# A change to a kernel

A Trainium2 kernel in raw Bass. Each change is traced through the code before it is run; then its result is given, and at the end why.

## The inputs

From the reference program:

~~~python
kernel_name = 'mk_gps_d2_gnn_r16_cf0e25'
~~~

The reference program's inputs, by name, type and shape:

~~~text
x: float32 [3125, 256]
src: int32 [100000]
dst: int32 [100000]
edge_weight: float32 [100000]
L0_gnn_eps: float32 [1]
L0_gnn_W1: float32 [256, 512]
L0_gnn_b1: float32 [512]
L0_gnn_W2: float32 [512, 256]
L0_gnn_b2: float32 [256]
L0_gnn_gamma: float32 [256]
L0_gnn_beta: float32 [256]
L0_mix_t: float32 [4]
L0_mix_w_qkv: float32 [256, 384]
L0_mix_mem_kv: float32 [2, 4, 32, 4]
L0_mix_w_out: float32 [128, 256]
L0_mix_b_out: float32 [256]
L0_mix_g_out: float32 [256]
L0_mix_g_pre: float32 [256]
L0_ffn_Wg: float32 [8, 256]
L0_ffn_bg: float32 [8]
L0_ffn_W1: float32 [8, 1024, 256]
L0_ffn_b1: float32 [8, 1024]
L0_ffn_W2: float32 [8, 256, 1024]
L0_ffn_b2: float32 [8, 256]
L1_gnn_W1: float32 [256, 256]
L1_gnn_b1: float32 [256]
L1_gnn_W2: float32 [256, 256]
L1_gnn_b2: float32 [256]
L1_mix_w_qkv: float32 [1536, 256]
L1_mix_w_out: float32 [256, 512]
L1_mix_b_out: float32 [256]
L1_ffn_Wr: float32 [256, 8]
L1_ffn_W1s: float32 [256, 1024]
L1_ffn_b1s: float32 [1024]
L1_ffn_W2s: float32 [1024, 256]
L1_ffn_b2s: float32 [256]
L1_ffn_W1p: float32 [8, 256, 1024]
L1_ffn_b1p: float32 [8, 1024]
L1_ffn_W2p: float32 [8, 1024, 256]
L1_ffn_b2p: float32 [8, 256]
~~~

## The kernel

This version passes the check below. Parts that the changes do not touch are left out, as marked.

~~~python
from contextlib import ExitStack
import concourse.bass as bass
from concourse import mybir
F32 = mybir.dt.float32
I32 = mybir.dt.int32
U32 = mybir.dt.uint32
ALU = mybir.AluOpType
ACT = mybir.ActivationFunctionType
AX = mybir.AxisListType.X
N = 3125
D = 256
T = 25
NP = T * 128
LAST = N - (T - 1) * 128
LANES = 8
SETS = 7
STEPS = 14
ET = SETS * LANES * STEPS
BANDS = 5
BW = NP // BANDS
CW = BW // 2
BLK = NP * 128
ZEROED = (0, 1, 2, 2, 3, 4, 4)
READY = (1, 2, 4, 5, 6)
NSLOT = 32
TS = 256
HID = 1024
P1 = 2 * HID + 8
P2 = 8 * D + D
ENGINES = ("pe", "dve", "act", "pool", "sp")
def flat(waits):
    out = []
    for w in waits:
        if isinstance(w, list):
            out += flat(w)
        elif w is not None:
            out.append(w)
    return out
class Plan:
    def __init__(self, sem):
        self.sem = sem
        self.q = {e: [] for e in ENGINES}
        self.count = {}
        self.handles = {}
    def bump(self, name, by):
        if name not in self.handles:
            self.handles[name] = self.sem(name)
        self.count[name] = self.count.get(name, 0) + by
        return (name, self.count[name])
    def do(self, en, fn, *waits, inc=True):
        tok = self.bump("s_" + en, 1) if inc else None
        self.q[en].append((flat(waits), fn, "s_" + en if inc else None, 1))
        return tok
    def dma(self, en, slot, out, in_, *waits, **kw):
        tok = self.bump("d_" + slot, 16)
        self.q[en].append((flat(waits), lambda e: e.dma_start(out, in_, **kw), "d_" + slot, 16))
        return tok
    def raw_dma(self, en, slot, fn, *waits):
        tok = self.bump("d_" + slot, 16)
        self.q[en].append((flat(waits), fn, "d_" + slot, 16))
        return tok
    def code(self, en, fn, *waits):
        self.q[en].append((flat(waits), fn, None, 0))
# ... lines 64 to 77 left out
    def __init__(self, bufs):
        self.bufs = bufs
        self.free = [[] for _ in bufs]
        self.held = [False] * len(bufs)
        self.i = -1
    def take(self):
        n = len(self.bufs)
        self.i = next(i % n for i in range(self.i + 1, self.i + 1 + n) if not self.held[i % n])
        self.held[self.i] = True
        return self.i, self.bufs[self.i], self.free[self.i]
    def give(self, i, *toks):
        self.held[i] = False
        self.free[i] = list(toks)
    def after(self, *toks):
        for f in self.free:
            f += flat(toks)
    def last(self):
        return flat(self.free)
def gps_kernel(nc, a, out):
    ctx = ExitStack()
    with ctx:
        def sb(name, shape, dt=F32):
            return ctx.enter_context(nc.sbuf_tensor(name, shape, dt))
        def dram(name, shape):
            return nc.dram_tensor(name, shape, F32, kind="Internal").ap()
        P = Plan(lambda name: ctx.enter_context(nc.semaphore(name)))
        do, dma = P.do, P.dma
        A = dram("adj", (NP * NP + LANES * 128, 2))
        YS = dram("ys", (NSLOT * TS, D))
        YO = dram("yo", (NSLOT * TS, D))
        X = sb("X", [128, T, D])
        XN = sb("XN", [128, T, D])
        XT = sb("XT", [128, 2, NP])
        H = sb("H", [128, 2, NP])
        WB = sb("WB", [128, 2 * (P1 + P2)])
        W1B = [WB[:, i * P1:(i + 1) * P1] for i in range(2)]
        W2B = [WB[:, 2 * P1 + i * P2:2 * P1 + (i + 1) * P2] for i in range(2)]
        ABUF = [WB[:, i * 2 * BW:(i + 1) * 2 * BW] for i in range(6)]
        DR = sb("DR", [128, NP])
        R1 = sb("R1", [128, 2, 8 * TS])
        SC = sb("SC", [128, 4, 512])
        CB = sb("CB", [128, 128 * 4 + 8 + 1 + 32 + 10 + 2])
        ident, tri = CB[:, 0:128], CB[:, 128:256]
        mask32, mask64 = CB[:, 256:384], CB[:, 384:512]
        iota8, vmask, starts = CB[:, 512:520], CB[:, 520:521], CB[:, 521:553]
        order, order2, spare = CB[:, 553:554], CB[:, 554:555], CB[:, 555:563]
        below, above = CB[:, 563:564], CB[:, 564:565]
        ones = sb("ones", [128, 128])
        wa = sb("wa", [128, 2048])
        wb_ = sb("wb_", [128, 2048])
        w1 = wa[:, 0:1024].rearrange("p (c n) -> p c n", c=2)
        w2 = wa[:, 1024:2048].rearrange("p (c n) -> p c n", c=4)
        wkv = wa[:, :].rearrange("p (c n) -> p c n", c=2)
        gw = wb_[:, 0:768].rearrange("p (c n) -> p c n", c=2)
        wo0 = wb_[:, 768:1024]
        wq = wb_[:, 0:1024].rearrange("p (c n) -> p c n", c=4)
        wo1 = wb_[:, 1024:2048].rearrange("p (c n) -> p c n", c=4)
        wg = [sb(f"wg{i}", [128, 2, 8]) for i in range(2)]
        gc = [sb(f"gc{i}", [128, 2, D]) for i in range(2)]
        cols = sb("cols", [128, 20])
        b1c, b2c, gac, bec = cols[:, 0:4], cols[:, 4:6], cols[:, 6:8], cols[:, 8:10]
        gprec, gb1, gb2, epsc = cols[:, 10:12], cols[:, 12:14], cols[:, 14:16], cols[:, 16:17]
        rows = sb("rows", [128, 3 * D + 8])
        bout0, gout0, bout1 = rows[:, 0:D], rows[:, D:2 * D], rows[:, 2 * D:3 * D]
        bg = rows[:, 3 * D:3 * D + 8]
        small = sb("small", [128, 1000])
        bankt = [ctx.enter_context(nc.psum_tensor(f"bank{i}", [128, 512], F32)) for i in range(8)]
        B = Ring([b[:, :] for b in bankt])
        edge = H[:, :, :].rearrange("p c n -> p (c n)")
        keyf = edge[:, 0:ET]
        dstf = edge[:, ET:2 * ET + 1]
        ewf = edge[:, 2 * ET + 1:3 * ET + 1]
        srcf = edge[:, NP:NP + ET]
        srci = edge[:, NP + ET:NP + 2 * ET].bitcast(I32)
        dsti = edge[:, NP + 2 * ET:NP + 3 * ET].bitcast(I32)
        wc = DR[:, 0:3 * ET].rearrange("p (t c) -> p t c", c=3)
        keyi = SC[:, 2:4, :].rearrange("p a n -> p (a n)")[:, 0:ET].bitcast(I32)
        SW = 2 * LANES * STEPS
        vals = [edge[:, o:o + SW] for o in (NP + 3 * BW, 3 * BW + SW, 3 * BW, NP + 4 * BW + SW, NP + 4 * BW, 4 * BW + SW, 4 * BW)]
        flagi = sb("flagi", [1, 1], I32)
        t_edge = [dma("act", "e0", srci, a["src"]), dma("act", "e1", dsti, a["dst"]),
                  dma("act", "e2", ewf, a["ew"])]
        t_cb = dma("act", "cb", CB[:, :], a["consts"])
        tz = do("dve", lambda e: e.memset(X[:, T - 1, :], 0.0))
        zero = R1[:, 0, :]
        diag = R1[:, 1, 1792:2048]
        t_zero = do("dve", lambda e: e.memset(zero, 0.0))
        t_x = [dma("act", "x0", X[:, 0:T - 1, :], a["x"][0:(T - 1) * 128, :].rearrange("(t p) d -> p t d", p=128)),
               dma("act", "x1", X[0:LAST, T - 1, :], a["x"][(T - 1) * 128:N, :], tz)]
        def cload(name, dst, src):
            return dma("act", name, dst, src)
# ... lines 169 to 189 left out
        td0 = do("dve", lambda e: e.memset(diag, 0.0))
        t_diag = do("dve", lambda e: e.tensor_copy(diag.rearrange("p (n k) -> p n k", k=2)[:, :, 0], ident), td0, t_cb)
        zt = []
        def fill(view, src):
            zt.append(dma("sp", f"z{len(zt) % 8}", view, src, t_zero, t_diag, zt[-8] if len(zt) >= 8 else None))
        t_band = []
        for b in range(T):
            c0 = b * BLK
            for r0, r1 in [(r, min(r + 8, e)) for f, e in ((0, b), (b + 1, T)) for r in range(f, e, 8)]:
                fill(A[c0 + r0 * 16384:c0 + r1 * 16384, :].rearrange("(p r) k -> p (r k)", p=128), zero[:, 0:(r1 - r0) * 256])
            fill(A[c0 + b * 16384:c0 + (b + 1) * 16384, :].rearrange("(p r) k -> p (r k)", p=128), diag)
            if b == 0:
                fill(A[NP * NP:, :].rearrange("(p r) k -> p (r k)", p=128), zero[:, 0:16])
            if b % (T // BANDS) == T // BANDS - 1:
                t_band.append(zt[-8:])
        ysv = YS.rearrange("(c p r) d -> c p (r d)", p=128, r=8)
        for i in range(NSLOT * TS // 1024):
            fill(ysv[i], zero)
        t_zread = zt[-8:]
        ts = do("dve", lambda e: e.tensor_copy(srcf, srci), t_edge)
        td = do("dve", lambda e: e.tensor_copy(dstf[:, 1:ET + 1], dsti), t_edge)
        td0 = do("dve", lambda e: e.tensor_copy(dstf[:, 0:1], dsti[:, 0:1]), t_edge)
        tk = do("dve", lambda e: e.tensor_scalar(dsti, dsti, 7, None, ALU.logical_shift_right), td, td0)
        tk = do("dve", lambda e: e.tensor_copy(keyf, dsti), tk)
        ts = do("dve", lambda e: e.scalar_tensor_tensor(srcf, srcf, 128.0, dstf[:, 1:ET + 1], ALU.mult, ALU.add), ts, td)
        tk = do("dve", lambda e: e.scalar_tensor_tensor(keyf, keyf, float(BLK - 128), srcf, ALU.mult, ALU.add), ts, tk)
        tw0 = do("dve", lambda e: e.tensor_copy(wc[:, :, 0], ewf), t_edge)
        tw1 = do("dve", lambda e: e.memset(wc[:, :, 1], 1.0))
        tw2 = do("dve", lambda e: e.tensor_copy(wc[:, :, 2], order.to_broadcast([128, ET])), t_cb)
        SP_ = SETS * STEPS
        mm = small[0:SP_, 0:7 * LANES].rearrange("p (k l) -> p k l", l=LANES)
        tmm, tsplit = [], []
        win = SC[:, :, :].rearrange("p a n -> p (a n)")[:, 0:2 * ET].rearrange("p (w l c) -> p w l c", w=2, l=LANES)
        for w in range(2):
            tsplit.append(do("dve", lambda e, w=w: e.tensor_copy(
                win[:, w, :, :].rearrange("p l (b s) -> p l b s", b=SETS),
                dstf[:, 1 - w:1 - w + ET].rearrange("p (b l s) -> p l b s", b=SETS, l=LANES)), td, td0))
        for l in range(LANES):
            bi, bk, fr = B.take()
            for w in range(2):
                t = do("pe", lambda e, bk=bk, w=w, l=l: e.transpose(
                    bk[0:SP_, w * 128:w * 128 + 128], win[:, w, l, :], ident), fr, tsplit, t_cb)
            t1 = do("dve", lambda e, bk=bk, l=l: e.tensor_reduce(mm[:, 0, l:l + 1], bk[0:SP_, 0:256], AX, ALU.max), t)
            t2 = do("dve", lambda e, bk=bk, l=l: e.tensor_reduce(mm[:, 1, l:l + 1], bk[0:SP_, 0:256], AX, ALU.min), t)
            B.give(bi, t1, t2)
            tmm += [t1, t2]
        tf = [do("dve", lambda e: e.tensor_tensor(mm[:, 2, 0:7], mm[:, 0, 0:7], mm[:, 1, 1:8], ALU.is_lt), tmm),
              do("dve", lambda e: e.memset(mm[:, 2, 7:8], 1.0)),
              do("dve", lambda e: e.tensor_scalar(mm[:, 3, :], mm[:, 0, :], below[0:SP_, :], None, ALU.is_lt), tmm, t_cb),
              do("dve", lambda e: e.tensor_scalar(mm[:, 4, :], mm[:, 1, :], above[0:SP_, :], None, ALU.is_ge), tmm, t_cb)]
        tlt = do("dve", lambda e: e.tensor_reduce(mm[:, 5, 0:1], mm[:, 2:5, :], mybir.AxisListType.XY, ALU.add), tf)
        bi, bk, fr = B.take()
        t = do("pe", lambda e, bk=bk: e.matmul(bk[0:1, 0:1], ones[0:SP_, 0:1], mm[:, 5, 0:1], start=True, stop=True),
               fr, tlt, t_ones)
        t_flag = do("dve", lambda e, bk=bk: e.tensor_scalar(flagi[0:1, 0:1], bk[0:1, 0:1], SP_ * 24 - 0.5, None, ALU.is_gt), t)
        B.give(bi, t_flag)
        eq = Ring([SC[:, 0, :], SC[:, 1, :], R1[:, 1, 0:512], R1[:, 1, 512:1024]])
        kv = keyf.rearrange("p (b l s) -> p b s l", b=SETS, l=LANES)
        ki4 = keyi.rearrange("p (b s l) -> p b s l", b=SETS, l=LANES)
        v4 = [v.rearrange("p (s l c) -> p s l c", l=LANES, c=2) for v in vals]
        wv = wc[:, :, :].rearrange("p (b l s) c -> p b s l c", b=SETS, l=LANES)
        dif = small[:, 0:56].rearrange("p (s l) -> p s l", l=LANES)
        late = small[:, 300:356].rearrange("p (s l) -> p s l", l=LANES)
        halves = [(b, s, 4 * h) for b in range(SETS) for s in range(STEPS) for h in range(2)]
        t_vals, t_key, tki = [], [], t_flag
        def keys(n):
            b, s, l0 = halves[n]
            bi, bk, fr = B.take()
            for j in range(4):
                t = do("pe", lambda e, j=j: e.transpose(
                    bk[:, j * 128:(j + 1) * 128], kv[:, b, s, l0 + j:l0 + j + 1].to_broadcast([128, 128]), ident),
                    fr, tk, t_cb, inc=(j == 3))
            ei, eb, efr = eq.take()
            te = do("dve", lambda e: e.tensor_tensor(
                eb.rearrange("p (j n) -> p j n", j=4), bk.rearrange("p (j n) -> p j n", j=4),
                kv[:, b, s, l0:l0 + 4].unsqueeze(2).to_broadcast([128, 4, 128]), ALU.is_equal), t, efr, tk)
            B.give(bi, te)
            return ei, eb, te
        ahead = [keys(0), keys(1)]
        for n, (b, s, l0) in enumerate(halves):
            if n % 14 == 0:
                vi, vb, vfr = B.take()
                v168 = vb[:, 0:168].rearrange("p (s l c) -> p s l c", l=LANES, c=3)
            ei, eb, te = ahead.pop(0)
            if n + 2 < len(halves):
                ahead.append(keys(n + 2))
            for j in range(4):
                l = l0 + j
                t = do("pe", lambda e, v168=v168, eb=eb, j=j, b=b, s=s, l=l: e.matmul(
                    v168[:, s % 7, l, :], eb[:, j * 128:(j + 1) * 128], wv[:, b, s, l, :], start=True, stop=True),
                    te, vfr, tw0, tw1, tw2, inc=(j == 3))
            eq.give(ei, t)
            if n % 14 == 13:
                s0 = s - 6
                tv = do("act", lambda e, v168=v168, b=b, s0=s0: e.copy(v4[b][:, s0:s0 + 7, :, :], v168[:, :, :, 0:2]), t, tk)
                tl = do("dve", lambda e, v168=v168: e.tensor_scalar(late, v168[:, :, :, 2], order2, None, ALU.is_gt), t, tv, tki)
                B.give(vi, tv, tl)
                tdf = do("dve", lambda e, b=b, s0=s0: e.tensor_tensor(
                    dif, spare.unsqueeze(1).to_broadcast([128, 7, LANES]), kv[:, b, s0:s0 + 7, :], ALU.subtract), tk, tki, t_cb)
                tdf = do("dve", lambda e: e.tensor_tensor(dif, dif, late, ALU.mult), tl, tdf)
                tki = do("dve", lambda e, b=b, s0=s0: e.tensor_tensor(
                    ki4[:, b, s0:s0 + 7, :], kv[:, b, s0:s0 + 7, :], dif, ALU.add), tdf)
                t_vals.append(tv)
                t_key.append(tki)
        t_prep = [t, tv, tki]
        for l in range(LANES):
            P.bump(f"d_lane{l}", 0)
        P.bump("s_band", 0)
        def scatter_all(e):
            lane = [P.handles[f"d_lane{l}"] for l in range(LANES)]
            band = P.handles["s_band"]
            apart = e.value_load(flagi[0:1, 0:1], min_val=0, max_val=1)
            def wait(toks):
                for name, v in flat([toks]):
                    e.wait_ge(P.handles[name], v)
            def steps(one_at_a_time):
                if one_at_a_time:
                    wait(t_band)
                for b in range(SETS):
                    if not one_at_a_time:
                        wait(t_band[ZEROED[b]])
                    for s in range(STEPS):
                        n = b * STEPS + s
                        if s % 7 == 0:
                            wait([t_vals[n // 7], t_key[n // 7]])
                        for l in range(LANES):
                            if s:
                                e.wait_ge(lane[l], 16 * n)
                            if one_at_a_time and (s or l):
                                e.wait_ge(lane[(l - 1) % LANES], 16 * (n + 1) if l else 16 * n)
                            c = n * LANES + l
                            e.indirect_dma_start(
                                A, bass.IndirectOffsetOnAxis(ap=keyi[:, c:c + 1], axis=0), vals[b][:, 2 * (s * LANES + l):2 * (s * LANES + l) + 2], None,
                                compute_op=ALU.add).then_inc(lane[l], 16)
                    for l in range(LANES):
                        e.wait_ge(lane[l], 16 * (b + 1) * STEPS)
                    for r in READY:
                        if r == b and not one_at_a_time:
                            e.sem_inc(band, 1)
                if one_at_a_time:
# ... lines 330 to 341 left out
        def rsqrt_of(dst, src, *waits, add=0.0, mul=1.0, low=None):
            if low is None:
                t = do("dve", lambda e: e.tensor_scalar(dst, src, mul, add, ALU.mult, ALU.add), *waits)
                t = do("act", lambda e: e.sqrt(dst, dst), t)
            else:
                t = do("act", lambda e: e.sqrt(dst, src), *waits)
                t = do("dve", lambda e: e.tensor_scalar(dst, dst, low, None, ALU.max), t)
            return do("dve", lambda e: e.reciprocal(dst, dst), t)
        def norm(waits, free):
            st = [do("dve", lambda e, t=t: e.bn_stats(st6[:, t, :], X[:, t, :]), waits) for t in range(T)]
            st = [do("dve", lambda e, t=t: e.bn_aggr(mv[:, t, :], st6[:, t, :]), st[t]) for t in range(T)]
            tr = rsqrt_of(rstd, mv[:, :, 1], st[-1], add=1e-5)
            return [do("dve", lambda e, t=t: e.tensor_scalar(XN[:, t, :], X[:, t, :], mv[:, t, 0:1], rstd[:, t:t + 1],
                                                             ALU.subtract, ALU.mult), tr, free) for t in range(T)]
        def turn(tn, free):
            done = []
            for c in range(2):
                for g in range(0, T, 4):
                    n = min(4, T - g)
                    bi, bk, fr = B.take()
                    for j in range(n):
                        t = do("pe", lambda e, bk=bk, j=j, g=g, c=c: e.transpose(
                            bk[:, j * 128:(j + 1) * 128], XN[:, g + j, c * 128:(c + 1) * 128], ident),
                            fr, tn[g + j], t_cb, inc=(j == n - 1))
                    t = do("act", lambda e, bk=bk, g=g, c=c, n=n: e.copy(
                        XT[:, c, g * 128:(g + n) * 128], bk[:, 0:n * 128]), t, free)
                    B.give(bi, t)
                    done.append(t)
            return done
        tn = norm([t_x, tz], [])
        tt = turn(tn, [])
        qkw = 385
        qk_hi = R1[:, 1, 0:3 * qkw]
        QK = [WB[:, t * qkw:(t + 1) * qkw] if t < 22 else qk_hi[:, (t - 22) * qkw:(t - 21) * qkw] for t in range(T)]
        groups = [(WB[:, 0:11 * qkw].rearrange("p (t c) -> p t c", c=qkw), 0, 11),
                  (WB[:, 11 * qkw:22 * qkw].rearrange("p (t c) -> p t c", c=qkw), 11, 11),
                  (qk_hi.rearrange("p (t c) -> p t c", c=qkw), 22, 3)]
        tgw = [do("dve", lambda e, c=c: e.tensor_scalar(gw[:, c, :], gw[:, c, :], gprec[:, c:c + 1], None, ALU.mult),
                  t_gw, t_cols) for c in range(2)]
        ss = small[:, 325:350]
        yob = [sb(f"yo{i}", [128, 2, D]) for i in range(2)]
        scratch = yob[0][:, 0, :]
        tss = None
# ... lines 385 to 424 left out
        bi, bk, fr = B.take()
# ... lines 426 to 432 left out
        bi, bk, fr = B.take()
# ... lines 434 to 449 left out
        bi, bk, fr = B.take()
# ... lines 451 to 460 left out
        bi, bk, fr = B.take()
# ... lines 462 to 464 left out
        bi, bk, fr = B.take()
# ... lines 466 to 471 left out
        to, tsq = [], None
# ... lines 473 to 528 left out
        dlast = [None] * BANDS
        def degree(st, band, av, tl):
            d = DR[:, band * BW:(band + 1) * BW]
            if st == 0:
                dlast[band] = do("dve", lambda e: e.tensor_copy(d, av[:, :, 0]), tl, t_prep)
            else:
                dlast[band] = do("dve", lambda e: e.tensor_tensor(d, d, av[:, :, 0], ALU.add), tl, dlast[band])
            return dlast[band]
        te1 = do("dve", lambda e: e.tensor_scalar(epsc, epsc, 1.0, None, ALU.add), t_eps)
        gin_done = {}
        def gin(c, n0, bk, tm):
            t = do("dve", lambda e: e.scalar_tensor_tensor(H[:, c, n0:n0 + CW], XT[:, c, n0:n0 + CW], epsc, bk[:, 0:CW],
                                                           ALU.mult, ALU.add), tm, te1, t_prep, tt)
            gin_done.setdefault(n0, []).append(t)
            return t, t
# ... lines 544 to 572 left out
        t_wkv = dma("sp", "w_kv", wkv, a["l_wkv"].rearrange("(c p) n -> p c n", p=128), th2)
# ... lines 574 to 612 left out
        rt = DR[:, :]
        def route(layer, tt, free):
            bi, bk, fr = B.take()
            for t in range(T):
# ... lines 617 to 697 left out
        NS = 4
        def spread(tpos, tn, waits):
            tsp = []
            for t in range(T):
                r = 128 if t < T - 1 else LAST
                for k in range(2):
                    n = 2 * t + k
                    tsp.append(P.raw_dma("pool", f"sp{n % NS}", lambda e, t=t, k=k, r=r: e.indirect_dma_start(
                        YS, bass.IndirectOffsetOnAxis(ap=pos[0:r, k, t:t + 1], axis=0), XN[0:r, t, :], None),
                        tpos, tn[t], waits, tsp[n - NS] if n >= NS else None))
            return tsp[-NS:]
        yin = Ring([SC[:, 0, :], SC[:, 1, :]])
# ... lines 710 to 731 left out
        def second(w, tw, hi, hb, tr, width, done):
            bi, bk, fr = B.take()
            for s in range(width // 128):
                for hc in range(8):
                    t = do("pe", lambda e, bk=bk, s=s, hc=hc, hb=hb: e.matmul(
                        bk[:, s * D:(s + 1) * D], hb[:, hc, s * 128:(s + 1) * 128],
                        w[:, hc * D:(hc + 1) * D], start=(hc == 0), stop=(hc == 7)),
                        fr, tr, tw, inc=(s == width // 128 - 1 and hc == 7))
            hbuf.give(hi, t)
            td = done(bk, t, w[:, 8 * D:8 * D + D])
            B.give(bi, td)
            return t, td
        def experts(pack, fun, tte, tsp, tt, free, shared=None):
            tst, items, pend, use = [], [], None, []
            def weights(half, ring, lo, hi, i):
                wi, wb, wfr = ring.take()
                def load(e):
                    ex = 8 if i is None else bass.ds(e.value_load(tei[0:1, i:i + 1], min_val=0, max_val=7), 1)
                    src = pack[8:9, :, lo:hi] if i is None else pack[ex, :, lo:hi]
                    return e.dma_start(wb, src.rearrange("o p k -> p (o k)"))
                return wi, wb, P.raw_dma("sp", f"w{half}{wi}", load, wfr, tte if i is not None else None)
            def finish(p):
                w2i, w2b, tw2, hi, hb, tr, width, done, keep = p
                t, td = second(w2b, tw2, hi, hb, tr, width, done)
                if not keep:
                    w2r.give(w2i, td)
                use.append(td)
            if shared is not None:
                sw = weights(1, w1r, 0, P1, None), weights(2, w2r, P1, P1 + P2, None)
                for i in range(13):
                    width = TS if i < 12 else 128
                    hi, hb, tr, t = first(sw[0][1], sw[0][2], lambda c, i=i, width=width: XT[:, c, i * TS:i * TS + width],
                                          tt, width, fun, free)
                    if i == 12:
                        w1r.give(sw[0][0], t, tr)
                    if pend:
                        finish(pend)
                    pend = (*sw[1], hi, hb, tr, width, lambda bk, t, b2, i=i, width=width: shared(i, width, bk, t, b2), i < 12)
            for i in range(NSLOT):
                wi, wb, tw = weights(1, w1r, 0, P1, i)
                w2 = weights(2, w2r, P1, P1 + P2, i)
                yi, yb, yfr = yin.take()
                ty = dma("sp", f"yin{yi}", yb.rearrange("p (s d) -> p s d", s=2),
                         YS[i * TS:(i + 1) * TS, :].rearrange("(s p) d -> p s d", p=128), yfr, tsp, free)
                bi, bk, fr = B.take()
                for s in range(2):
                    for c in range(2):
                        t = do("pe", lambda e, bk=bk, yb=yb, s=s, c=c: e.transpose(
                            bk[:, c * TS + s * 128:c * TS + (s + 1) * 128],
                            yb[:, s * D + c * 128:s * D + (c + 1) * 128], ident), fr, ty, inc=(s == 1 and c == 1))
                yin.give(yi, t)
                xi, xb, xfr = yT.take()
                tx = do("dve", lambda e, bk=bk, xb=xb: e.tensor_copy(xb, bk), t, xfr, free)
                B.give(bi, tx)
                if pend:
                    finish(pend)
                hi, hb, tr, t = first(wb, tw, lambda c, xb=xb: xb[:, c * TS:(c + 1) * TS], tx, TS, fun, free)
                w1r.give(wi, t, tr)
                yT.give(xi, t)
                def done(bk, t, b2, i=i):
                    oi, ob, ofr = yo.take()
                    td = do("dve", lambda e: e.tensor_tensor(
                        ob[:, :, :], bk.rearrange("p (s d) -> p s d", s=2),
                        b2.unsqueeze(1).to_broadcast([128, 2, D]), ALU.add), t, ofr)
                    to = dma("pool", f"yo{oi}", YO[i * TS:(i + 1) * TS, :].rearrange("(s p) d -> p s d", p=128), ob[:, :, :], td)
                    yo.give(oi, to)
                    tst.append(to)
                    return td
                pend = (*w2, hi, hb, tr, TS, done, False)
            finish(pend)
            return tst[-2:], [use[-1], use[-2], w1r.last(), w2r.last(), hbuf.last(), yT.last()]
        NG = 8
        gbuf = Ring([XN[:, i, :] for i in range(NG)])
        def gather(tst, tpr, tx, waits):
            done = []
            for t in range(T):
                r = 128 if t < T - 1 else LAST
                tl = tx[t]
                for k in range(2):
                    gi, gb, gfr = gbuf.take()
                    tg = P.raw_dma("pool", f"g{gi}", lambda e, t=t, k=k, r=r, gb=gb: e.indirect_dma_start(
                        gb[0:r, :], None, YO, bass.IndirectOffsetOnAxis(ap=pos[0:r, k, t:t + 1], axis=0)), tst, gfr, waits)
                    tl = do("dve", lambda e, t=t, k=k, r=r, gb=gb: e.scalar_tensor_tensor(
                        X[0:r, t, :], gb[0:r, :], prob[0:r, k, t:t + 1], X[0:r, t, :], ALU.mult, ALU.add), tg, tl, tpr)
                    gbuf.give(gi, tl)
                done.append(tl)
            return done
        tn = norm(tx, [th, tx])
        tt = turn(tn, [th])
# ... lines 821 to 823 left out
        for j in range(NP // CW):
# ... lines 825 to 828 left out
            t1 = do("dve", lambda e, bk=bk, d=d: e.tensor_scalar(d, bk[:, 0:CW], 1e-30, None, ALU.max), t)
            t2 = do("dve", lambda e, bk=bk, m=m: e.tensor_scalar(m, bk[:, 0:CW], 0.0, None, ALU.is_gt), t,
                    tdr[j - 4] if j >= 4 else None)
            B.give(bi, t1, t2)
            t1 = do("act", lambda e, d=d: e.sqrt(d, d), t1)
            t1 = do("dve", lambda e, d=d: e.reciprocal(d, d), t1)
            tdr.append(do("dve", lambda e, d=d, m=m: e.tensor_tensor(d, d, m, ALU.mult), t1, t2))
        dcol = small[:, 860:885]
        tdc = None
        for t in range(T):
            m = SC[:, 3, 0:128]
            tdc = do("dve", lambda e, t=t, m=m: e.tensor_tensor(m, DR[:, t * 128:(t + 1) * 128], ident, ALU.mult), tdr, tdc)
            tdc = do("dve", lambda e, t=t, m=m: e.tensor_reduce(dcol[:, t:t + 1], m, AX, ALU.add), tdc)
        tst, u = experts(a["f0_pack"], ACT.Relu, tte, tsp, tt, [tpos, tpr, tte, tdc])
        ablk.after(u)
        tx = gather(tst, tpr, tx, [tsp])
        tn = norm(tx, [tx])
        tt = turn(tn, [u])
        acc = B.take()
        kvb = Ring([R1[:, i // 2, (i % 2) * 1024:(i % 2) * 1024 + 1024] for i in range(4)])
        sqb = Ring([SC[:, 2 * i:2 * i + 2, :].rearrange("p a b -> p (a b)") for i in range(2)])
        dt4 = acc[1].rearrange("p (j n) -> p j n", j=4)
        afr = acc[2]
        live = {}
        tdot = None
        def mix_a(t):
            ki, kb_, kfr = kvb.take()
            k16 = kb_.rearrange("p (g d) -> p g d", d=64)
            s0 = 40 * ki
            s16, v16, g8 = small[:, s0:s0 + 16], small[:, s0 + 16:s0 + 32], small[:, s0 + 32:s0 + 40]
            tcp = []
            for c2 in range(2):
                bi, bk, fr = B.take()
                for c in range(2):
                    tm = do("pe", lambda e, bk=bk, c=c, c2=c2: e.matmul(
                        bk, XT[:, c, t * 128:(t + 1) * 128], wkv[:, c, c2 * 512:(c2 + 1) * 512],
                        start=(c == 0), stop=(c == 1)), fr, tt, t_wkv, inc=(c == 1))
                t1 = do("act", lambda e, bk=bk, c2=c2: e.copy(kb_[:, c2 * 512:(c2 + 1) * 512], bk), tm, kfr, u)
                B.give(bi, t1)
                tcp.append(t1)
            t1 = do("dve", lambda e: e.tensor_reduce(s16, k16, AX, ALU.add), tcp, kfr, u, tn)
            t1 = do("dve", lambda e: e.tensor_scalar(s16, s16, 1.0 / 64, None, ALU.mult), t1)
            t1 = do("pool", lambda e: e.tensor_tensor(
                k16, k16, s16.unsqueeze(2).to_broadcast([128, 16, 64]), ALU.subtract), t1)
            live[t] = (ki, kb_, k16, v16, g8, t1)
        def mix_b(t):
            ki, kb_, k16, v16, g8, t1 = live[t]
            si, sq, sfr = sqb.take()
            t2 = do("act", lambda e: e.activation(sq, kb_, ACT.Square), t1, sfr, u)
            t2 = do("dve", lambda e: e.tensor_reduce(v16, sq.rearrange("p (g d) -> p g d", d=64), AX, ALU.add), t2, t1)
            sqb.give(si, t2)
            t2 = do("dve", lambda e: e.tensor_scalar(v16, v16, 1.0 / 64, 1e-5, ALU.mult, ALU.add), t2)
            live[t] = (ki, kb_, k16, v16, g8, do("dve", lambda e: e.tensor_tensor(g8, v16[:, 0:8], v16[:, 8:16], ALU.mult), t2))
        def mix_c(t):
            ki, kb_, k16, v16, g8, t2 = live.pop(t)
            r = 128 if t < T - 1 else LAST
            t2 = do("act", lambda e: e.sqrt(g8, g8), t2)
            t2 = do("dve", lambda e: e.reciprocal(g8, g8), t2)
            t2 = do("dve", lambda e: e.tensor_tensor(
                k16[:, 0:8, :], k16[:, 0:8, :], g8.unsqueeze(2).to_broadcast([128, 8, 64]), ALU.mult), t2)
            for j in range(4):
                td = do("pe", lambda e, j=j: e.matmul(
                    dt4[:, j, :], kb_[0:r, 512 + j * 128:512 + (j + 1) * 128], kb_[0:r, j * 128:(j + 1) * 128],
                    start=(t == 0 and j == 0), stop=(t == T - 1), skip_group_check=True), t2, afr, inc=(j == 3))
            kvb.give(ki, td)
            return td
        for t in range(T + 3):
            if t < T:
                mix_a(t)
            if 1 <= t < T + 1:
                mix_b(t - 1)
            if t >= 3:
                tdot = mix_c(t - 3)
        bd = R1[:, 0, 0:512].rearrange("p (j n) -> p j n", j=4)
        rj = R1[:, 0, 512:1536].rearrange("p (j n) -> p j n", j=4)
        mw = R1[:, 1, 0:512].rearrange("p (c n) -> p c n", c=2)
        t = do("dve", lambda e: e.scalar_tensor_tensor(
            bd, dt4, 1.0 / N, mask64.unsqueeze(1).to_broadcast([128, 4, 128]), ALU.mult, ALU.mult), tdot)
        B.give(acc[0], t)
        trj = []
        for j in range(4):
            bi, bk, fr = B.take()
            t1 = do("pe", lambda e, bk=bk, j=j: e.matmul(bk[:, 0:D], bd[:, j, :], wo1[:, j, :], start=True, stop=True),
                    fr, t, t_wo1)
            t1 = do("dve", lambda e, bk=bk, j=j: e.tensor_copy(rj[:, j, :], bk[:, 0:D]), t1)
# ... lines 914 to 952 left out
        def conv(k, before, waits):
            def evac(c, n0, bk, tm):
                i, s, sfr = cs.take()
                t = do("dve", lambda e: e.tensor_tensor(s, bk[:, 0:CW], DR[:, n0:n0 + CW], ALU.mult), tm, sfr, waits)
                t2 = do("dve", lambda e: e.tensor_scalar(s, s, 0.9, b9[:, k, c:c + 1], ALU.mult, ALU.add), t, tb9)
                t2 = do("dve", lambda e: e.scalar_tensor_tensor(H[:, c, n0:n0 + CW], before[:, c, n0:n0 + CW], 0.1, s,
                                                               ALU.mult, ALU.add), t2, waits)
                cs.give(i, t2)
                return t, t2
            return evac
# ... lines 963 to 967 left out
        tn = norm(tx, [tc2])
        tt = turn(tn, [tc1, txa])
        tpos, tpr, tte = route(1, tt, [tmw, txa, tst])
        tsp = spread(tpos, tn, [tst])
        def shared(i, width, bk, t, b2):
            n = width // 128
            xv = X[:, 2 * i:2 * i + n, :]
            t = do("dve", lambda e: e.tensor_tensor(
                xv, xv, bk[:, 0:n * D].rearrange("p (t d) -> p t d", d=D), ALU.add), t, tn)
            tx[2 * i:2 * i + n] = [do("dve", lambda e: e.tensor_tensor(
                xv, xv, b2.unsqueeze(1).to_broadcast([128, n, D]), ALU.add), t)] * n
            return tx[2 * i]
# ... lines 980 to 989 left out
        def _(e):
            P.emit("sp", e)
        @block.scalar
        def _(e):
            P.emit("act", e)
        @block.gpsimd
        def _(e):
            P.emit("pool", e)
        @block.vector
        def _(e):
            P.emit("dve", e)
        @block.tensor
        def _(e):
            P.emit("pe", e)
def _layout(i):
    import numpy as np
    f = {k: np.asarray(v) for k, v in i.items()}
    def tiles(v, fill):
        pad = np.full(ET * 128 - v.shape[0], fill, v.dtype)
        return np.ascontiguousarray(np.concatenate([v, pad]).reshape(ET, 128).T)
    def pcol(v):
        return v.reshape(-1, 128).T
    def pack(w1, b1, w2, b2):
        n = w1.shape[0]
        return np.concatenate([
            w1.reshape(n, 2, 128, HID).transpose(0, 2, 1, 3).reshape(n, 128, 2 * HID),
            b1.reshape(n, 8, 128).transpose(0, 2, 1),
            w2.reshape(n, 8, 128, D).transpose(0, 2, 1, 3).reshape(n, 128, 8 * D),
            np.broadcast_to(b2[:, None, :], (n, 128, D))], axis=2)
    k = np.arange(128)
    consts = np.concatenate([
        np.eye(128), k[:, None] < k[None, :], k[:, None] // 32 == k[None, :] // 32, k[:, None] // 64 == k[None, :] // 64,
        np.broadcast_to(np.arange(8), (128, 8)), (k < LAST)[:, None],
        np.broadcast_to(np.arange(NSLOT) * TS, (128, NSLOT)), 3.0 ** (64 - k[:, None]), 2 * 3.0 ** (64 - k[:, None]),
        NP * NP + np.arange(LANES)[None, :] * 128 + k[:, None],
        BW * (np.array(ZEROED)[np.minimum(k // STEPS, SETS - 1)][:, None] + 1),
        BW * (np.array(READY)[None, :] < (k // STEPS)[:, None]).sum(axis=1)[:, None]], axis=1).astype(np.float32)
    mem = f["L0_mix_mem_kv"].reshape(2, 128, 4)
    return {
        "x": f["x"], "src": tiles(f["src"], NP - 1), "dst": tiles(f["dst"], NP - 1), "ew": tiles(f["edge_weight"], 0),
        "consts": consts,
        "g_w1": f["L0_gnn_W1"], "g_w2": f["L0_gnn_W2"], "eps": f["L0_gnn_eps"],
        "m_wqkv": f["L0_mix_w_qkv"], "m_wout": f["L0_mix_w_out"], "m_bout": f["L0_mix_b_out"], "m_gout": f["L0_mix_g_out"],
# ... lines 1033 to 1037 left out
        "l_bout": f["L1_mix_b_out"],
        "cols": np.concatenate([pcol(f["L0_gnn_b1"]), pcol(f["L0_gnn_b2"]), pcol(f["L0_gnn_gamma"]), pcol(f["L0_gnn_beta"]),
                                pcol(f["L0_mix_g_pre"]), pcol(f["L1_gnn_b1"]), pcol(f["L1_gnn_b2"])], axis=1),
        "f0_pack": pack(f["L0_ffn_W1"].transpose(0, 2, 1), f["L0_ffn_b1"], f["L0_ffn_W2"].transpose(0, 2, 1), f["L0_ffn_b2"]),
# ... lines 1042 to 1046 left out
def kernel(**inputs):
# ... lines 1048 to 1053 left out
    for name, v in _layout(inputs).items():
        v = _np.ascontiguousarray(v)
        arrays["in_" + name] = v
        args[name] = nc.dram_tensor("in_" + name, v.shape, _mybir.dt.from_np(v.dtype), kind="ExternalInput").ap()
    out = nc.dram_tensor("out_0", (N, D), _mybir.dt.float32, kind="ExternalOutput").ap()
# ... lines 1059 to 1062 left out
~~~

## The check

Each version is built for the chip and then run in the instruction-level simulator with its race detector on. The run must end, and the outputs must be finite and agree with the reference within bounds. A version can fail by a data race, a semaphore race, a deadlock, NaN or inf, wrong values, a read of memory that it has not written, or a refusal by the build. The simulator fills memory that was never written with NaN and refuses most reads of bytes that still belong to an earlier tile.

## Change 1, to the kernel above

~~~diff
--- before.py
+++ after.py
@@ -3,6 +3,7 @@
 from concourse import mybir
 F32 = mybir.dt.float32
 I32 = mybir.dt.int32
+BF16 = mybir.dt.bfloat16
 U32 = mybir.dt.uint32
 ALU = mybir.AluOpType
 ACT = mybir.ActivationFunctionType
@@ -12,9 +13,9 @@
 T = 25
 NP = T * 128
 LAST = N - (T - 1) * 128
-LANES = 8
+LANES = 16
 SETS = 7
-STEPS = 14
+STEPS = 7
 ET = SETS * LANES * STEPS
 BANDS = 5
 BW = NP // BANDS
@@ -116,12 +117,12 @@
         DR = sb("DR", [128, NP])
         R1 = sb("R1", [128, 2, 8 * TS])
         SC = sb("SC", [128, 4, 512])
-        CB = sb("CB", [128, 128 * 4 + 8 + 1 + 32 + 10 + 2])
+        CB = sb("CB", [128, 128 * 4 + 8 + 1 + 32 + 2 + LANES + 2])
         ident, tri = CB[:, 0:128], CB[:, 128:256]
         mask32, mask64 = CB[:, 256:384], CB[:, 384:512]
         iota8, vmask, starts = CB[:, 512:520], CB[:, 520:521], CB[:, 521:553]
-        order, order2, spare = CB[:, 553:554], CB[:, 554:555], CB[:, 555:563]
-        below, above = CB[:, 563:564], CB[:, 564:565]
+        order, order2, spare = CB[:, 553:554], CB[:, 554:555], CB[:, 557:557 + LANES]
+        below, above = CB[:, 555:556], CB[:, 556:557]
         ones = sb("ones", [128, 128])
         wa = sb("wa", [128, 2048])
         wb_ = sb("wb_", [128, 2048])
@@ -150,7 +151,8 @@
         srcf = edge[:, NP:NP + ET]
         srci = edge[:, NP + ET:NP + 2 * ET].bitcast(I32)
         dsti = edge[:, NP + 2 * ET:NP + 3 * ET].bitcast(I32)
-        wc = DR[:, 0:3 * ET].rearrange("p (t c) -> p t c", c=3)
+        wc = DR[:, 0:5 * ET // 2].bitcast(BF16).rearrange("p (t c) -> p t c", c=5)
+        rest = DR[:, 5 * ET // 2:7 * ET // 2]
         keyi = SC[:, 2:4, :].rearrange("p a n -> p (a n)")[:, 0:ET].bitcast(I32)
         SW = 2 * LANES * STEPS
         vals = [edge[:, o:o + SW] for o in (NP + 3 * BW, 3 * BW + SW, 3 * BW, NP + 4 * BW + SW, NP + 4 * BW, 4 * BW + SW, 4 * BW)]
@@ -199,7 +201,7 @@
                 fill(A[c0 + r0 * 16384:c0 + r1 * 16384, :].rearrange("(p r) k -> p (r k)", p=128), zero[:, 0:(r1 - r0) * 256])
             fill(A[c0 + b * 16384:c0 + (b + 1) * 16384, :].rearrange("(p r) k -> p (r k)", p=128), diag)
             if b == 0:
-                fill(A[NP * NP:, :].rearrange("(p r) k -> p (r k)", p=128), zero[:, 0:16])
+                fill(A[NP * NP:, :].rearrange("(p r) k -> p (r k)", p=128), zero[:, 0:2 * LANES])
             if b % (T // BANDS) == T // BANDS - 1:
                 t_band.append(zt[-8:])
         ysv = YS.rearrange("(c p r) d -> c p (r d)", p=128, r=8)
@@ -213,9 +215,13 @@
         tk = do("dve", lambda e: e.tensor_copy(keyf, dsti), tk)
         ts = do("dve", lambda e: e.scalar_tensor_tensor(srcf, srcf, 128.0, dstf[:, 1:ET + 1], ALU.mult, ALU.add), ts, td)
         tk = do("dve", lambda e: e.scalar_tensor_tensor(keyf, keyf, float(BLK - 128), srcf, ALU.mult, ALU.add), ts, tk)
-        tw0 = do("dve", lambda e: e.tensor_copy(wc[:, :, 0], ewf), t_edge)
-        tw1 = do("dve", lambda e: e.memset(wc[:, :, 1], 1.0))
-        tw2 = do("dve", lambda e: e.tensor_copy(wc[:, :, 2], order.to_broadcast([128, ET])), t_cb)
+        t = do("dve", lambda e: e.tensor_copy(wc[:, :, 0], ewf), t_edge)
+        t = do("dve", lambda e: e.tensor_tensor(rest, ewf, wc[:, :, 0], ALU.subtract), t)
+        t = do("dve", lambda e: e.tensor_copy(wc[:, :, 1], rest), t)
+        t = do("dve", lambda e: e.tensor_tensor(rest, rest, wc[:, :, 1], ALU.subtract), t)
+        tw0 = do("dve", lambda e: e.tensor_copy(wc[:, :, 2], rest), t)
+        tw1 = do("dve", lambda e: e.memset(wc[:, :, 3], 1.0))
+        tw2 = do("dve", lambda e: e.tensor_copy(wc[:, :, 4], order.to_broadcast([128, ET])), t_cb)
         SP_ = SETS * STEPS
         mm = small[0:SP_, 0:7 * LANES].rearrange("p (k l) -> p k l", l=LANES)
         tmm, tsplit = [], []
@@ -241,19 +247,17 @@
         bi, bk, fr = B.take()
         t = do("pe", lambda e, bk=bk: e.matmul(bk[0:1, 0:1], ones[0:SP_, 0:1], mm[:, 5, 0:1], start=True, stop=True),
                fr, tlt, t_ones)
-        t_flag = do("dve", lambda e, bk=bk: e.tensor_scalar(flagi[0:1, 0:1], bk[0:1, 0:1], SP_ * 24 - 0.5, None, ALU.is_gt), t)
+        t_flag = do("dve", lambda e, bk=bk: e.tensor_scalar(flagi[0:1, 0:1], bk[0:1, 0:1], SP_ * 3 * LANES - 0.5, None, ALU.is_gt), t)
         B.give(bi, t_flag)
-        eq = Ring([SC[:, 0, :], SC[:, 1, :], R1[:, 1, 0:512], R1[:, 1, 512:1024]])
+        eq = Ring([v.bitcast(BF16) for v in (SC[:, 0, 0:256], SC[:, 0, 256:512], SC[:, 1, 0:256], SC[:, 1, 256:512])])
         kv = keyf.rearrange("p (b l s) -> p b s l", b=SETS, l=LANES)
         ki4 = keyi.rearrange("p (b s l) -> p b s l", b=SETS, l=LANES)
         v4 = [v.rearrange("p (s l c) -> p s l c", l=LANES, c=2) for v in vals]
         wv = wc[:, :, :].rearrange("p (b l s) c -> p b s l c", b=SETS, l=LANES)
-        dif = small[:, 0:56].rearrange("p (s l) -> p s l", l=LANES)
-        late = small[:, 300:356].rearrange("p (s l) -> p s l", l=LANES)
-        halves = [(b, s, 4 * h) for b in range(SETS) for s in range(STEPS) for h in range(2)]
+        quads = [(b, s, l) for b in range(SETS) for s in range(STEPS) for l in range(0, LANES, 4)]
         t_vals, t_key, tki = [], [], t_flag
         def keys(n):
-            b, s, l0 = halves[n]
+            b, s, l0 = quads[n]
             bi, bk, fr = B.take()
             for j in range(4):
                 t = do("pe", lambda e, j=j: e.transpose(
@@ -266,32 +270,37 @@
             B.give(bi, te)
             return ei, eb, te
         ahead = [keys(0), keys(1)]
-        for n, (b, s, l0) in enumerate(halves):
-            if n % 14 == 0:
+        for n, (b, s, l0) in enumerate(quads):
+            s0, ns = (0, 4) if s < 4 else (4, STEPS - 4)
+            if s == s0 and l0 == 0:
                 vi, vb, vfr = B.take()
-                v168 = vb[:, 0:168].rearrange("p (s l c) -> p s l c", l=LANES, c=3)
+                sums = vb[:, 0:ns * LANES * 5].rearrange("p (s l c) -> p s l c", l=LANES, c=5)
             ei, eb, te = ahead.pop(0)
-            if n + 2 < len(halves):
+            if n + 2 < len(quads):
                 ahead.append(keys(n + 2))
             for j in range(4):
-                l = l0 + j
-                t = do("pe", lambda e, v168=v168, eb=eb, j=j, b=b, s=s, l=l: e.matmul(
-                    v168[:, s % 7, l, :], eb[:, j * 128:(j + 1) * 128], wv[:, b, s, l, :], start=True, stop=True),
+                t = do("pe", lambda e, sums=sums, eb=eb, j=j, b=b, s=s, s0=s0, l=l0 + j: e.matmul(
+                    sums[:, s - s0, l, :], eb[:, j * 128:(j + 1) * 128], wv[:, b, s, l, :], start=True, stop=True),
                     te, vfr, tw0, tw1, tw2, inc=(j == 3))
             eq.give(ei, t)
-            if n % 14 == 13:
-                s0 = s - 6
-                tv = do("act", lambda e, v168=v168, b=b, s0=s0: e.copy(v4[b][:, s0:s0 + 7, :, :], v168[:, :, :, 0:2]), t, tk)
-                tl = do("dve", lambda e, v168=v168: e.tensor_scalar(late, v168[:, :, :, 2], order2, None, ALU.is_gt), t, tv, tki)
-                B.give(vi, tv, tl)
-                tdf = do("dve", lambda e, b=b, s0=s0: e.tensor_tensor(
-                    dif, spare.unsqueeze(1).to_broadcast([128, 7, LANES]), kv[:, b, s0:s0 + 7, :], ALU.subtract), tk, tki, t_cb)
-                tdf = do("dve", lambda e: e.tensor_tensor(dif, dif, late, ALU.mult), tl, tdf)
-                tki = do("dve", lambda e, b=b, s0=s0: e.tensor_tensor(
-                    ki4[:, b, s0:s0 + 7, :], kv[:, b, s0:s0 + 7, :], dif, ALU.add), tdf)
-                t_vals.append(tv)
+            if s == s0 + ns - 1 and l0 == LANES - 4:
+                s1 = s0 + ns
+                dif = small[:, 0:ns * LANES].rearrange("p (s l) -> p s l", l=LANES)
+                late = small[:, 300:300 + ns * LANES].rearrange("p (s l) -> p s l", l=LANES)
+                tc = do("act", lambda e, sums=sums, b=b, s0=s0, s1=s1: e.copy(v4[b][:, s0:s1, :, 1], sums[:, :, :, 3]), t, tk)
+                tv = do("dve", lambda e, sums=sums, b=b, s0=s0, s1=s1: e.tensor_reduce(
+                    v4[b][:, s0:s1, :, 0], sums[:, :, :, 0:3], AX, ALU.add), t, tk)
+                tl = do("dve", lambda e, sums=sums, late=late: e.tensor_scalar(
+                    late, sums[:, :, :, 4], order2, None, ALU.is_gt), t, tki)
+                B.give(vi, tc, tv, tl)
+                tdf = do("dve", lambda e, b=b, s0=s0, s1=s1, ns=ns, dif=dif: e.tensor_tensor(
+                    dif, spare.unsqueeze(1).to_broadcast([128, ns, LANES]), kv[:, b, s0:s1, :], ALU.subtract), tk, tki, t_cb)
+                tdf = do("dve", lambda e, dif=dif, late=late: e.tensor_tensor(dif, dif, late, ALU.mult), tl, tdf)
+                tki = do("dve", lambda e, b=b, s0=s0, s1=s1, dif=dif: e.tensor_tensor(
+                    ki4[:, b, s0:s1, :], kv[:, b, s0:s1, :], dif, ALU.add), tdf)
+                t_vals.append([tc, tv])
                 t_key.append(tki)
-        t_prep = [t, tv, tki]
+        t_prep = [t, tv, tc, tki]
         for l in range(LANES):
             P.bump(f"d_lane{l}", 0)
         P.bump("s_band", 0)
@@ -310,8 +319,8 @@
                         wait(t_band[ZEROED[b]])
                     for s in range(STEPS):
                         n = b * STEPS + s
-                        if s % 7 == 0:
-                            wait([t_vals[n // 7], t_key[n // 7]])
+                        if s in (0, 4):
+                            wait([t_vals[2 * b + s // 4], t_key[2 * b + s // 4]])
                         for l in range(LANES):
                             if s:
                                 e.wait_ge(lane[l], 16 * n)
@@ -368,7 +377,7 @@
                     B.give(bi, t)
                     done.append(t)
             return done
-        tn = norm([t_x, tz], [])
+        tn = norm([t_x, tz, t_prep], [])
         tt = turn(tn, [])
         qkw = 385
         qk_hi = R1[:, 1, 0:3 * qkw]
@@ -839,6 +848,12 @@
             m = SC[:, 3, 0:128]
             tdc = do("dve", lambda e, t=t, m=m: e.tensor_tensor(m, DR[:, t * 128:(t + 1) * 128], ident, ALU.mult), tdr, tdc)
             tdc = do("dve", lambda e, t=t, m=m: e.tensor_reduce(dcol[:, t:t + 1], m, AX, ALU.add), tdc)
+        w16 = small[:, 0:32].rearrange("p (c g) -> p c g", c=2)
+        wkv4 = wkv.rearrange("p c (g d) -> p c g d", d=64)
+        t = do("dve", lambda e: e.tensor_reduce(w16, wkv4, AX, ALU.add), t_wkv, t_prep)
+        t = do("dve", lambda e: e.tensor_scalar(w16, w16, 1.0 / 64, None, ALU.mult), t)
+        t_wkvc = [do("dve", lambda e, c=c: e.tensor_tensor(
+            wkv4[:, c], wkv4[:, c], w16[:, c].unsqueeze(2).to_broadcast([128, 16, 64]), ALU.subtract), t) for c in range(2)]
         tst, u = experts(a["f0_pack"], ACT.Relu, tte, tsp, tt, [tpos, tpr, tte, tdc])
         ablk.after(u)
         tx = gather(tst, tpr, tx, [tsp])
@@ -850,55 +865,47 @@
         dt4 = acc[1].rearrange("p (j n) -> p j n", j=4)
         afr = acc[2]
         live = {}
-        tdot = None
         def mix_a(t):
             ki, kb_, kfr = kvb.take()
-            k16 = kb_.rearrange("p (g d) -> p g d", d=64)
-            s0 = 40 * ki
-            s16, v16, g8 = small[:, s0:s0 + 16], small[:, s0 + 16:s0 + 32], small[:, s0 + 32:s0 + 40]
-            tcp = []
+            si, sq, sfr = sqb.take()
+            v16, g8 = small[:, 24 * ki:24 * ki + 16], small[:, 24 * ki + 16:24 * ki + 24]
+            banks, tsq = [], []
             for c2 in range(2):
                 bi, bk, fr = B.take()
                 for c in range(2):
                     tm = do("pe", lambda e, bk=bk, c=c, c2=c2: e.matmul(
                         bk, XT[:, c, t * 128:(t + 1) * 128], wkv[:, c, c2 * 512:(c2 + 1) * 512],
-                        start=(c == 0), stop=(c == 1)), fr, tt, t_wkv, inc=(c == 1))
-                t1 = do("act", lambda e, bk=bk, c2=c2: e.copy(kb_[:, c2 * 512:(c2 + 1) * 512], bk), tm, kfr, u)
-                B.give(bi, t1)
-                tcp.append(t1)
-            t1 = do("dve", lambda e: e.tensor_reduce(s16, k16, AX, ALU.add), tcp, kfr, u, tn)
-            t1 = do("dve", lambda e: e.tensor_scalar(s16, s16, 1.0 / 64, None, ALU.mult), t1)
-            t1 = do("pool", lambda e: e.tensor_tensor(
-                k16, k16, s16.unsqueeze(2).to_broadcast([128, 16, 64]), ALU.subtract), t1)
-            live[t] = (ki, kb_, k16, v16, g8, t1)
-        def mix_b(t):
-            ki, kb_, k16, v16, g8, t1 = live[t]
-            si, sq, sfr = sqb.take()
-            t2 = do("act", lambda e: e.activation(sq, kb_, ACT.Square), t1, sfr, u)
-            t2 = do("dve", lambda e: e.tensor_reduce(v16, sq.rearrange("p (g d) -> p g d", d=64), AX, ALU.add), t2, t1)
+                        start=(c == 0), stop=(c == 1)), fr, tt, t_wkvc, inc=(c == 1))
+                tsq.append(do("act", lambda e, bk=bk, c2=c2: e.activation(
+                    sq[:, c2 * 512:(c2 + 1) * 512], bk, ACT.Square), tm, sfr, u))
+                banks.append((bi, bk))
+            tv = do("act", lambda e, bk=bk: e.copy(kb_[:, 512:1024], bk), tm, kfr, u)
+            B.give(bi, tv)
+            t2 = do("dve", lambda e: e.tensor_reduce(v16, sq.rearrange("p (g d) -> p g d", d=64), AX, ALU.add), tsq, kfr, u, tn)
             sqb.give(si, t2)
             t2 = do("dve", lambda e: e.tensor_scalar(v16, v16, 1.0 / 64, 1e-5, ALU.mult, ALU.add), t2)
-            live[t] = (ki, kb_, k16, v16, g8, do("dve", lambda e: e.tensor_tensor(g8, v16[:, 0:8], v16[:, 8:16], ALU.mult), t2))
-        def mix_c(t):
-            ki, kb_, k16, v16, g8, t2 = live.pop(t)
+            t2 = do("dve", lambda e: e.tensor_tensor(g8, v16[:, 0:8], v16[:, 8:16], ALU.mult), t2)
+            live[t] = (ki, kb_, g8, *banks[0], tm, tv, t2)
+        def mix_b(t):
+            ki, kb_, g8, bi, bk, tm, tv, t2 = live.pop(t)
             r = 128 if t < T - 1 else LAST
             t2 = do("act", lambda e: e.sqrt(g8, g8), t2)
             t2 = do("dve", lambda e: e.reciprocal(g8, g8), t2)
             t2 = do("dve", lambda e: e.tensor_tensor(
-                k16[:, 0:8, :], k16[:, 0:8, :], g8.unsqueeze(2).to_broadcast([128, 8, 64]), ALU.mult), t2)
+                kb_[:, 0:512].rearrange("p (g d) -> p g d", d=64), bk.rearrange("p (g d) -> p g d", d=64),
+                g8.unsqueeze(2).to_broadcast([128, 8, 64]), ALU.mult), t2, tm, u)
+            B.give(bi, t2)
             for j in range(4):
                 td = do("pe", lambda e, j=j: e.matmul(
                     dt4[:, j, :], kb_[0:r, 512 + j * 128:512 + (j + 1) * 128], kb_[0:r, j * 128:(j + 1) * 128],
-                    start=(t == 0 and j == 0), stop=(t == T - 1), skip_group_check=True), t2, afr, inc=(j == 3))
+                    start=(t == 0 and j == 0), stop=(t == T - 1), skip_group_check=True), t2, tv, afr, inc=(j == 3))
             kvb.give(ki, td)
             return td
-        for t in range(T + 3):
+        for t in range(T + 2):
             if t < T:
                 mix_a(t)
-            if 1 <= t < T + 1:
-                mix_b(t - 1)
-            if t >= 3:
-                tdot = mix_c(t - 3)
+            if t >= 2:
+                tdot = mix_b(t - 2)
         bd = R1[:, 0, 0:512].rearrange("p (j n) -> p j n", j=4)
         rj = R1[:, 0, 512:1536].rearrange("p (j n) -> p j n", j=4)
         mw = R1[:, 1, 0:512].rearrange("p (c n) -> p c n", c=2)
@@ -1021,9 +1028,9 @@
         np.eye(128), k[:, None] < k[None, :], k[:, None] // 32 == k[None, :] // 32, k[:, None] // 64 == k[None, :] // 64,
         np.broadcast_to(np.arange(8), (128, 8)), (k < LAST)[:, None],
         np.broadcast_to(np.arange(NSLOT) * TS, (128, NSLOT)), 3.0 ** (64 - k[:, None]), 2 * 3.0 ** (64 - k[:, None]),
-        NP * NP + np.arange(LANES)[None, :] * 128 + k[:, None],
         BW * (np.array(ZEROED)[np.minimum(k // STEPS, SETS - 1)][:, None] + 1),
-        BW * (np.array(READY)[None, :] < (k // STEPS)[:, None]).sum(axis=1)[:, None]], axis=1).astype(np.float32)
+        BW * (np.array(READY)[None, :] < (k // STEPS)[:, None]).sum(axis=1)[:, None],
+        NP * NP + np.arange(LANES)[None, :] * 128 + k[:, None]], axis=1).astype(np.float32)
     mem = f["L0_mix_mem_kv"].reshape(2, 128, 4)
     return {
         "x": f["x"], "src": tiles(f["src"], NP - 1), "dst": tiles(f["dst"], NP - 1), "ew": tiles(f["edge_weight"], 0),
~~~

### Trace

1. The diff, hunk by hunk.
   - `BF16` is added.
   - `LANES` 8→16 and `STEPS` 14→7.
   - `CB` is resized, with `below`, `above`, `spare` moved.
   - `wc` becomes five bf16 columns in `DR`, and `rest` is new.
   - The spare-row fill is `2 * LANES` wide.
   - The weight is split in three by DVE.
   - The flag threshold changes, the `eq` ring becomes bf16 in `SC`, and `quads` replaces `halves`.
   - The bank evacuation is rewritten as `tc`, `tv`, `tl`.
   - The scatter waits use `2 * b + s // 4`.
   - The first `norm` waits on `t_prep`.
   - `wkv` is centred through `w16`.
   - The mix stages go from three to two.
   - `_layout` reorders `consts`.

2. Sizes. `ET` is 7·16·7 = 784, as 7·8·14 was. `SW` is 224, unchanged. `SP_` falls from 98 to 49. `CB` holds 512+8+1+32 = 553 columns, then order 553, order2 554, below 555, above 556, spare 557:573. Its width is 553+2+16+2 = 573. `consts` lists the blocks in that order. Agreement is complete.

3. Spare rows of `A`. There are 16·128 = 2048 rows of 2; with p = 128, r is 16, so 32 values per partition, which `zero[:, 0:2 * LANES]` supplies. The largest key is below 10,242,048, under 2^24, so fp32 keys are exact.

4. `wc` and `rest`. `DR[:, 0:1960]` as bf16 is 3920 = 784·5 elements; `rest` is columns 1960:2744 of 3200. The chain copy, subtract, copy, subtract, copy waits on `t` each time, and `tw0` is its end. Each part of the weight is written before it is read. Is `order` spoiled by bf16? The first of equal keys sums to under 1.5 times its own power, a later one to at least 4 times, against a bar of 2; rounding near 2^-9 cannot cross it.

5. The `eq` ring. Each slot is 256 fp32 words, seen as 512 bf16 values, so four 128-column blocks fit. Slots lie in `SC[:, 0:2]`, which `win` (1568 columns) also covers. The first `te` waits for a PE transpose issued after all the `win` transposes, and the Trainium skill's TensorE page states that matmuls complete in program order. The reuse is closed. Both matmul operands are bf16, and PSUM output stays fp32.

6. The window test, with `LANES` = 16. `mm = small[0:SP_, 0:7 * LANES]` viewed as `(k l)` now has 16 cells per row of k. The lane loop writes `mm[:, 0, l:l + 1]` and `mm[:, 1, l:l + 1]` for l = 0..15, so rows 0 and 1 are full. Rows 3 and 4 are written with `mm[:, 3, :]` and `mm[:, 4, :]`, all 16 cells.
   Row 2 is written by `e.tensor_tensor(mm[:, 2, 0:7], mm[:, 0, 0:7], mm[:, 1, 1:8], ALU.is_lt)` and `e.memset(mm[:, 2, 7:8], 1.0)`. No hunk touches these lines. They fill cells 0..7 only.

7. Who writes `mm[:, 2, 8:16]`? In `small` these are columns 2·16+8 = 40 to 47 of partitions 0..48. With 8 lanes the row was complete: 0:7 and 7:8 make 8.
   The next reader is `tlt`: `e.tensor_reduce(mm[:, 5, 0:1], mm[:, 2:5, :], mybir.AxisListType.XY, ALU.add)`, which now covers 3·16 = 48 cells per partition. The threshold `SP_ * 3 * LANES - 0.5` also counts 48 cells.
   Among printed lines no earlier write reaches columns 40:48. `dif` at `small[:, 0:ns * LANES]` comes after `t_flag`. `norm` is issued later on DVE and now also waits on `t_prep`. Lines 169 to 189 are left out; nothing printed needs `small` cleared there. So 8 never-written cells per partition enter the sum on every schedule.

8. Consequence. The simulator's fill makes `mm[:, 5, 0:1]` NaN on all 49 partitions, and the ones-matmul carries it to `bk[0:1, 0:1]`. The comparison `is_gt` with NaN would be false, giving a flag of 0. The name `apart` suggests that this selects the one-at-a-time scatter, so the final numbers might well be right; the deciding lines of `scatter_all` are partly left out. The fault therefore lies in the read itself, not in the output values.

9. Quads. s = 0..3 gives (0, 4), s = 4..6 gives (4, 3). A bank holds 4·16·5 = 320 columns, then 240, both under 512. The first take is at s = 0, l0 = 0, the close at s = 3, l0 = 12; the last close is at s = 6, l0 = 12. Each matmul is a complete group, so the bits cleared by `start` harm no open sum. Each set appends two entries; scatter index 2b + s//4 reads 0, 1 for b = 0 and 12, 13 for b = 6. The nested `[tc, tv]` is flattened by `wait`.

10. Evacuation of the bank. Before, `tl` waited on `t, tv, tki`, with `tv` on ACT, so ACT's read ended before DVE's. Now `tc` (ACT, reading `sums[:, :, :, 3]`) waits on `t, tk`, and `tv` (DVE, reading `sums[:, :, :, 0:3]`) also waits on `t, tk`; `tl` waits on `t, tki`. Does anything order ACT and DVE? No printed wait names `tc` before `tv` or `tl`. Both read the same bank on all four quadrants. The Trainium skill's PSUM page says that two engines on one bank and quadrant collide, reads against reads included. This is a second fault on the chip, met after `tlt`; whether the detector counts two reads is not shown.

11. Value tiles. `tc` writes component 1 and `tv` component 0, disjoint 4-byte words. `vals[1]` and `vals[2]` overlie `ewf`, whose last reads precede `tw0`; the matmuls wait on `tw0`, so the overwriting is ordered.

12. Mix stages. `wkv4` is centred after `t_wkv`, and the matmuls wait on `t_wkvc`. At most three `kvb` slots of 4 are held. Bank 1 of each tile is read by ACT alone. Bank 0 is read by ACT for `Square`, then by DVE after `t2`, whose chain contains both `tsq` tokens, so that pair is ordered. PE's final matmuls wait on both `t2` and `tv`. Pool's subtraction is removed and its consumers go with it.

13. Weighing. The unwritten cells `mm[:, 2, 8:16]` are read on every schedule and come earliest, before the first quad. The unordered ACT and DVE reads of one bank come later and depend on timing or on the detector. The forecast is a failure at `tlt`, by a read of memory never written, which could also be reported as NaN on the way.

Verdict before the run: it reads memory that it has not written, or goes out of bounds (chance of passing: 8 in 100).

### Result

The version read memory that it had not written, or went out of bounds.

~~~text
RuntimeError: Attempt to read data for sbuf tensor small (id: 24) accessed memory that's partially uninitialized
~~~

## Trying a fix

Steps 6 and 7 found this fault: the message's `small` holds `mm`, and `tlt` reads the unwritten `mm[:, 2, 8:16]`. A repair must compare all neighbouring lane pairs and set the last cell. Tying both writes to `LANES` supplies this. Step 10's unordered bank reads receive a wait too.

~~~diff
--- before.py
+++ after.py
@@ -240,6 +240,6 @@
             B.give(bi, t1, t2)
             tmm += [t1, t2]
-        tf = [do("dve", lambda e: e.tensor_tensor(mm[:, 2, 0:7], mm[:, 0, 0:7], mm[:, 1, 1:8], ALU.is_lt), tmm),
-              do("dve", lambda e: e.memset(mm[:, 2, 7:8], 1.0)),
+        tf = [do("dve", lambda e: e.tensor_tensor(mm[:, 2, 0:LANES - 1], mm[:, 0, 0:LANES - 1], mm[:, 1, 1:LANES], ALU.is_lt), tmm),
+              do("dve", lambda e: e.memset(mm[:, 2, LANES - 1:LANES], 1.0)),
               do("dve", lambda e: e.tensor_scalar(mm[:, 3, :], mm[:, 0, :], below[0:SP_, :], None, ALU.is_lt), tmm, t_cb),
               do("dve", lambda e: e.tensor_scalar(mm[:, 4, :], mm[:, 1, :], above[0:SP_, :], None, ALU.is_ge), tmm, t_cb)]
@@ -290,5 +290,5 @@
                 tc = do("act", lambda e, sums=sums, b=b, s0=s0, s1=s1: e.copy(v4[b][:, s0:s1, :, 1], sums[:, :, :, 3]), t, tk)
                 tv = do("dve", lambda e, sums=sums, b=b, s0=s0, s1=s1: e.tensor_reduce(
-                    v4[b][:, s0:s1, :, 0], sums[:, :, :, 0:3], AX, ALU.add), t, tk)
+                    v4[b][:, s0:s1, :, 0], sums[:, :, :, 0:3], AX, ALU.add), t, tk, tc)
                 tl = do("dve", lambda e, sums=sums, late=late: e.tensor_scalar(
                     late, sums[:, :, :, 4], order2, None, ALU.is_gt), t, tki)
~~~

Cells 0:15 and 15:16 now fill row 2, so all 48 cells that `tlt` sums are written, and the flag test covers all 15 lane boundaries. The wait on `tc` orders ACT's bank read before DVE's; `tc` needs only `t` and `tk`, so no cycle arises. The remaining risk is a later fault that the early stop hid, in the scatter's left-out lines or in `w16`, which reuses columns of `small`. A pass is more likely than not. Chance of passing: 77 in 100.

The patched version passed the check.

The run confirms that the patched version passes the whole check; it was not run on a chip. The row fix cures the fault, since cells 7 to 14 now hold real lane comparisons and cell 15 holds the constant 1.0. The wait on `tc` gives up the overlap of ACT's copy with DVE's reduction, and no run tested that hunk alone. `tl` names no `tc`, but it stands behind `tv` in DVE's queue, so it needs no wait of its own.

## Why change 1 failed

The rule is the check's own: a version can fail by a read of memory that it has not written, and this `tensor_reduce` was refused whatever the value would have led to. In the passing kernel `LANES` was 8, and the literal slices of 7 and 1 cells happened to fill the row.

On a chip the sum would include leftover SBUF contents and eight lane comparisons would be missing, so `flagi`, which feeds `apart`, would rest on garbage. It could choose the wrong scatter mode.

The trace in hindsight. The forecast before the first run was right, and steps 6 and 7 decided it. The NaN course in step 8 was not run, since the simulator refused the read first, and its account of the flag leans on `scatter_all`, partly left out. Step 7 rests on left-out lines not writing these columns of `small`; the message names `small` but no columns, and the pass with row 2 filled bears the step out. Step 10's pair, ACT's `tc` against DVE's `tv` and `tl`, is ordered in the patched version: `tv` waits on `tc`, and `tl` follows in the same queue. Whether the detector would have objected to those reads was not run; the Trainium skill's PSUM page says that read against read collides on a chip.

To carry over. When a constant that sizes a view is changed, search for literal slices of that view (`0:7`, `7:8`, `1:8`) and recount the cells written against the cells that later reads of the view cover.
